# A change to a kernel

A Trainium2 kernel in raw Bass. Each change is traced through the code before it is run; then its result is given, and at the end why.

## The inputs

From the reference program:

~~~python
kernel_name = 'mk_vit_tower_cls_d1_tok_img512_r4_f48026'
~~~

The reference program's inputs, by name, type and shape:

~~~text
x: float32 [8, 512, 64, 2]
cls_tok: float32 [1, 1, 128]
L0_tok_w1: float32 [64, 8]
L0_tok_w2: float32 [64, 8]
L0_tok_w3: float32 [64, 64]
L0_tok_w4: float32 [64, 8]
L0_tok_w5: float32 [64, 8]
L0_tok_w6: float32 [64, 64]
L0_tok_w7: float32 [64, 8]
L0_tok_w8: float32 [64, 8]
L0_tok_w9: float32 [64, 64]
L0_tok_w10: float32 [64, 8]
L0_tok_w11: float32 [64, 8]
L0_tok_w12: float32 [64, 64]
L0_tok_alpha: float32 [1]
L0_tok_gamma: float32 [1]
L0_attn_Wq: float32 [128, 512]
L0_attn_Wk: float32 [128, 512]
L0_attn_rel_content_bias: float32 [1, 8, 1, 64]
L0_ffn_Wr: float32 [128, 8]
L0_ffn_br: float32 [8]
L0_ffn_W1: float32 [8, 128, 512]
L0_ffn_b1: float32 [8, 512]
L0_ffn_W2: float32 [8, 512, 128]
L0_ffn_b2: float32 [8, 128]
~~~

## The kernel

This version passes the check below. Parts that the changes do not touch are left out, as marked.

~~~python
from contextlib import ExitStack
import numpy as np
import concourse.bass as bass
from concourse import mybir
B, L, C = 8, 512, 64
D = 2 * C
DQ = C // 8
ATT = 4
H, DK = 8, 64
DV = D // H
EX, F = 8, 512
P = 128
LT = L // P
FB = F // P
LN_EPS = 1e-5
F32 = mybir.dt.float32
F32R = mybir.dt.float32r
U32 = mybir.dt.uint32
ACT = mybir.ActivationFunctionType
ALU = mybir.AluOpType
AX_X = mybir.AxisListType.X
ROWS = 32
SHIFT = 3 * DQ
VW = C + 2
TOK = B * L + B
TILE = 256
HALF = TILE // P
CAP = -(-TOK // TILE) * TILE
XROWS = EX * CAP + TILE
RW = P + 2
NT = (2 * TOK + EX * (TILE - 1)) // TILE
THR = CAP // TILE
DUMP = TOK
ZROWS = TOK + TILE
FW_B1, FW_W2, FW_B2 = F, F + FB, F + FB + F
FW = FW_B2 + D
FBUF = 3
C_ID, C_SEL, C_HALF, C_IOTA = 0, P, 3 * P, 4 * P
C_MQ, C_MK, C_ONE, C_NHALF = C_IOTA + EX, C_IOTA + EX + 1, C_IOTA + EX + 2, C_IOTA + EX + 3
C_OWN = C_NHALF + 1
C_ONES = C_OWN + ATT
C_W = C_ONES + P
R_LT, R_DOWN, R_ECAP = C_W, C_W + P, C_W + P + EX
R_THR = R_ECAP + EX
R_TRI = R_THR + THR
R_TILE = R_TRI + EX * EX
R_ID = R_TILE + NT
R_DUMP = R_ID + B * LT + 1
R_W = R_DUMP + HALF
def constants():
    c = np.zeros((P, R_W), np.float32)
    c[:, C_ID:C_ID + P] = np.eye(P)
    for h in range(H):
        for part in range(2):
            for d in range(DV):
                c[(h % 4) * 2 * DV + part * DV + d, C_SEL + (h // 4) * P + h * DV + d] = 0.5
    c[:, C_HALF:C_HALF + P] = 0.5 * np.eye(P)
    c[:, C_IOTA:C_IOTA + EX] = np.arange(EX)
    for a in range(ATT):
        r = a * ROWS
        c[r:r + ROWS, C_OWN + a] = 1.0
        c[r + DQ:r + 2 * DQ, C_MQ] = -1.0
        c[r + SHIFT + 1, C_MQ] = -1.0
        c[r + 2 * DQ:r + 3 * DQ, C_MK] = -1.0
        c[r + SHIFT:r + SHIFT + 2, C_MK] = 1.0
        c[r + SHIFT:r + SHIFT + 2, C_ONE] = 1.0
    c[:, C_NHALF] = -0.5
    c[:, C_ONES:C_ONES + P] = 1.0
    p = np.arange(P)
    c[:, R_LT:R_LT + P] = p[:, None] < p[None, :]
    c[:, R_DOWN:R_DOWN + EX] = EX - np.arange(EX)
    c[:, R_ECAP:R_ECAP + EX] = CAP * np.arange(EX)
    c[:, R_THR:R_THR + THR] = TILE * np.arange(THR) + 1
    e = np.arange(EX)
    c[:, R_TRI:R_TRI + EX * EX] = (e[None, :] <= e[:, None]).reshape(1, -1)
    c[:, R_TILE:R_TILE + NT] = np.arange(NT)
    c[:, R_ID:R_ID + B * LT] = P * np.arange(B * LT)[None, :] + p[:, None]
    c[:, R_ID + B * LT] = B * L + p
    c[:, R_DUMP:R_DUMP + HALF] = DUMP + P * np.arange(HALF)[None, :] + p[:, None]
    return c
ELEMENT_KINDS = {"exp": LT, "tanh": 4 * LT}
RING = 4
LAG = 4
W_SLOTS = {"k": 1, "q": 1, "v": 1, "max": 1, "shift": 1, "norm": 1, "exp": 1, "tanh": 1, "ft": 1, "fu": 2, "fy": 1}
M_KINDS = ("xT", "tk", "tq", "g", "mix", "yT", "logits", "rank")
def parse(text):
    steps = []
    for w in text.split():
        k = w.rstrip("0123456789") if w not in ("ln1", "ln2", "top2") else w
        steps.append((k, int(w[len(k):] or 0)))
    return steps
FIRST_HALF = parse("""
    k q v0 setup0 v1 max0 max1 max2 max3 max4 max5 max6 max7 setup1 max8 max9 max10 max11 max12 max13 max14
    max15 setup2 neg shift qshift exp0 exp1 exp2 exp3 setup3 exp4 exp5 exp6 exp7 setup4 exp8 exp9 exp10 exp11
    setup5 exp12 exp13 exp14 exp15
""")
ORDER = parse("""
    norm0 norm1 norm2 norm3 ln1 xT xp k q tk tq v0 g0 v1 g1 tanh0 max0 tanh1 tanh2 max1 tanh3 max2 g2
    tanh4 max3 tanh5 tanh6 g3 tanh7 max4 tanh8 tanh9 tanh10 tanh11 max5 tanh12 tanh13 g4 max6 max7
    tanh14 tanh15 g5 max8 tanh16 tanh17 tanh18 max9 tanh19 g6 max10 tanh20 tanh21
    tanh22 max11 tanh23 g7 tanh24 max12 max13 tanh25 tanh26 tanh27 max14 tanh28 max15
    tanh29 neg tanh30 tanh31 shift qshift mix mid exp0 exp1 exp2 ln2 exp3 exp4 exp5 exp6 yT exp7
    exp8 logits top2 exp9 exp10 exp11 exp12 rank exp13 exp14 exp15
""")
FIRST_KINDS = ("k", "q", "v", "max", "neg", "shift", "qshift", "exp")
CLASS_AT = {"tanh4": "cls0", "tanh7": "clp0 cls1", "tanh12": "cls2", "tanh14": "clp2 cls3", "tanh16": "clp3 cls4",
            "tanh19": "cls5", "tanh22": "clp5 cls6"}
def experts():
    steps = [("ft", 0), ("fu", 0), ("ft", 1)]
    for i in range(NT):
        steps += [("fu", i + 1)] * (i + 1 < NT) + [("ft", i + 2)] * (i + 2 < NT) + [("fy", i)]
    return steps
def plan():
    steps = [(k, i, 0) for k, i in FIRST_HALF]
    for b in range(B):
        for k, i in ORDER:
            if k not in FIRST_KINDS:
                steps.append((k, i, b))
            elif b + 1 < B:
                steps.append((k, i, b + 1))
            if b == B - 1:
                steps += [(ck, ci, B) for ck, ci in parse(CLASS_AT.get(f"{k}{i}", ""))]
    steps.append(("sched", 0, B))
    return steps + [(k, i, B) for k, i in experts()]
def with_uses(steps):
    out, waiting, full = [], [], []
    def use():
        nonlocal full
        u = waiting.pop(0)
        out.extend(full + [("use", u[1], u[2], u[0])])
        full = [("read", u[1], u[2], u[0])] * ((u[1] + 1) % ELEMENT_KINDS[u[0]] == 0)
        if u[0] == "exp":
            out.extend(full)
            full = []
    for s in steps:
        if s[0] in ELEMENT_KINDS:
            out.append(s)
            waiting.append(s)
            if len(waiting) > LAG:
                use()
            continue
        needs = {"norm": "exp", "mix": "tanh"}.get(s[0])
        if needs:
            while any(w[0] == needs and w[2] == s[2] for w in waiting):
                use()
            out.extend(full)
            full = []
        out.append(s)
    while waiting:
        use()
    return out + full
PLAN = with_uses(plan())
def places():
    w, e, m, nw, ne, nm = {}, {}, {}, 0, 0, 0
    for s in PLAN:
        w[s], e[s], m[s] = nw, ne, nm
        nw += W_SLOTS.get(s[0], 0)
        ne += s[0] in ELEMENT_KINDS
        nm += s[0] in M_KINDS
    return w, e, m
W_AT, E_AT, M_AT = places()
def slot(s, j=0):
    return (W_AT[s] + j) % RING
def eslot(s):
    return E_AT[s] % RING
def tile(t):
    return slice(t * P, (t + 1) * P)
def build(nc, A):
    with ExitStack() as ctx:
        def sb(name, shape, dt=F32):
            return ctx.enter_context(nc.sbuf_tensor(name, shape, dt))
        def sem(name):
            return ctx.enter_context(nc.semaphore(name))
        con = sb("con", [P, R_W])
        wqk = sb("wqk", [P, 2 * P])
        wv = sb("wv", [P, ATT * C])
        wr = sb("wr", [P, EX])
        brb = sb("brb", [P, EX])
        ag = sb("ag", [P, 2])
        biasT = sb("biasT", [DK, H])
        clsr = sb("clsr", [B, D])
        clsx = sb("clsx", [B, D])
        hc = sb("hc", [B, D])
        mh, ml = sb("mh", [P, H, P], F32R), sb("ml", [P, H, P], F32R)
        u = sb("u", [P, H])
        rreph, rrepl = sb("rreph", [P, P], F32R), sb("rrepl", [P, P], F32R)
        greph, grepl = sb("greph", [P, P], F32R), sb("grepl", [P, P], F32R)
        kc = sb("kc", [DK, H])
        cc = sb("cc", [P, 24])
        xin = sb("xin", [P, L])
        trnd = sb("trnd", [P, L], F32R)
        kz = sb("kz", [P, ATT, L], F32R)
        kk = sb("kk", [P, L], F32R)
        qs = sb("qs", [P, L], F32R)
        v1h, v1l = sb("v1h", [P, LT * ATT, VW], F32R), sb("v1l", [P, LT * ATT, VW], F32R)
        nm = sb("nm", [P, LT, P])
        e = sb("e", [P, RING, L])
        eh, el = sb("eh", [P, RING, L], F32R), sb("el", [P, RING, L], F32R)
        ot = sb("ot", [P, ATT, L])
        AT = sb("AT", [P, 2, L])
        h1 = sb("h1", [P, 2, LT, D])
        x = sb("x", [P, LT, D])
        xT, yT = sb("xT", [P, 2, L]), sb("yT", [P, L])
        xh, xl = sb("xh", [P, 2, L], F32R), sb("xl", [P, 2, L], F32R)
        vz = sb("vz", [P, 2, LT, H, P], F32R)
        gf = sb("gf", [P, L])
        gh, gl = sb("gh", [P, 2, L], F32R), sb("gl", [P, 2, L], F32R)
        tk, tq = sb("tk", [P, L]), sb("tq", [P, L])
        colc = sb("colc", [P, B])
        sm = sb("sm", [P, 160])
        rows = sb("rows", [P, 2, LT, RW])
        crows = sb("crows", [P, 2, RW])
        pr = sb("pr", [P, 2, LT, EX])
        one = sb("one", [P, 2, LT, EX])
        am = sb("am", [P, LT, EX])
        pre = sb("pre", [P, LT + 1, EX])
        rk = sb("rk", [P, LT, EX])
        rt = sb("rt", [P, 3, LT, EX])
        posu = sb("posu", [P, 2, LT], U32)
        sd = sb("sd", [1, 1024])
        sched = sb("sched", [1, 2 * NT], U32)
        fw = sb("fw", [P, FBUF, FW])
        fr = sb("fr", [P, FBUF, HALF, RW])
        fx = sb("fx", [P, 2, TILE])
        hs = sb("hs", [P, 2, FB, TILE])
        yb = sb("yb", [P, HALF, D])
        ys = sb("ys", [P, 2, HALF, D])
        blank = sb("blank", [P, HALF, RW])
        Xs = nc.dram_tensor("Xs", [XROWS, RW], F32).ap()
        fwd = nc.dram_tensor("fwd", [EX, P, FW], F32).ap()
        Z = nc.dram_tensor("Z", [ZROWS, D], F32).ap()
        W = ctx.enter_context(nc.psum_tensor("W", [P, RING, L], F32))
        AC = ctx.enter_context(nc.psum_tensor("AC", [P, 2, L], F32))
        M = ctx.enter_context(nc.psum_tensor("M", [P, L], F32))
        Y = ctx.enter_context(nc.psum_tensor("Y", [P, L], F32))
        ident = con[:, C_ID:C_ID + P]
        ones = con[:, C_ONES:C_ONES + P]
        wqT, wkT = (ot[0:DK, 2 * k:2 * k + 2, :].rearrange("p a (h d) -> p (a h) d", d=P) for k in range(2))
        m32 = (h1[:, 0, :, :], h1[:, 1, :, :])
        FIRST = ((con[:, 0:C_W], A["consts"][:, 0:C_W]), (wqk[:], A["wqk"]), (wv[:], A["wv"]))
        SMALL = ((wqT, A["wqT"]), (wkT, A["wkT"]), (wr[:], A["wr"]), (brb[:], A["brb"]), (ag[:], A["ag"]),
                 (biasT[:], A["biasT"]), (clsr[:], A["cls"]), (yT[:], A["wk"]), (con[:, C_W:R_W], A["consts"][:, C_W:R_W]))
        first_in, consts_in, xin_ready = sem("first_in"), sem("consts_in"), sem("xin_ready")
        pool_set, blank_ready, blank_done = sem("pool_set"), sem("blank_ready"), sem("blank_done")
        setup_pe, setup_dve, setup_act, setup_pool = sem("setup_pe"), sem("setup_dve"), sem("setup_act"), sem("setup_pool")
        w_ready = sem("w_ready")
        w_read = [sem(f"w_read{i}") for i in range(RING)]
        m_ready, m_read = sem("m_ready"), sem("m_read")
        parts_ready, parts_used = sem("parts_ready"), sem("parts_used")
        e_read = sem("e_read")
        t_read = [sem("t_read0"), sem("t_read1")]
        k_ready, kz_ready = sem("k_ready"), sem("kz_ready")
        rounded, shift_rows, shift_ready, v1_hi = sem("rounded"), sem("shift_rows"), sem("shift_ready"), sem("v1_hi")
        var1_ready, rstd1_ready, var2_ready, rstd2_ready = sem("var1"), sem("rstd1"), sem("var2"), sem("rstd2")
        x_ready, vz_hi, vz_ready, xp_ready = sem("x_ready"), sem("vz_hi"), sem("vz_ready"), sem("xp_ready")
        g_ready, ck_ready, col_ready = sem("g_ready"), sem("ck_ready"), sem("col_ready")
        base_done, cls_base_done = [sem("base_done0"), sem("base_done1")], sem("cls_base_done")
        row_ready, copy_ready = sem("row_ready"), sem("copy_ready")
        logits_ready, ex_ready = sem("logits_ready"), sem("ex_ready")
        route_ready, pos_ready, xs_done = sem("route_ready"), sem("pos_ready"), sem("xs_done")
        cls_pe, cls_dve, cls_act, cls_pool = sem("cls_pe"), sem("cls_dve"), sem("cls_act"), sem("cls_pool")
        sched_ready, fwd_done = sem("sched_ready"), sem("fwd_done")
        fw_in = [sem(f"fw_in{i}") for i in range(FBUF)]
        fr_in = [sem(f"fr_in{i}") for i in range(FBUF)]
        ys_ready, sc_done, out_done = sem("ys_ready"), sem("sc_done"), sem("out_done")
        chain = sem("chain")
        def wait(eng, s, k):
            if k > 0:
                eng.wait_ge(s, k)
        def wait_full(eng, s, j=0):
            wait(eng, w_ready, W_AT[s] + j + 1)
        def wait_read(eng, s, j=0, before=0):
            wait(eng, w_read[slot(s, j)], (W_AT[s] + j) // RING + 1 - before)
        def wait_e(eng, sm_, s, before=0):
            wait(eng, sm_, E_AT[s] + 1 - before)
        def wait_m(eng, s):
            wait(eng, m_ready, M_AT[s] + 1)
        def wait_m_read(eng, s, before=0):
            wait(eng, m_read, M_AT[s] + 1 - before)
        XC, BK, TCC, CCX, T1, LOGIT = 0, 1, 2, 3, 4, 5
        VAR, RSTD, MV, BN = 8, 9, 10, 12
        S_BN, S_MV, S_VE, S_RS = (0, 64), (24, 88), (32, 96), (36, 100)
        S_DEN, S_ST, S_SX, S_SB, S_R = 40, 48, 50, 52, 104
        nhalf = con[:, C_NHALF:C_NHALF + 1]
        urep, rrep, grep = tq[:, 0:P], tk[:, 0:P], tk[:, P:2 * P]
        block = ctx.enter_context(nc.Block())
        @block.sync
        def _(sp):
            for dst, src in FIRST:
                sp.dma_start(dst, src).then_inc(first_in, 16)
            sp.dma_start(xin[:], A["xT"][0]).then_inc(xin_ready, 16)
            for dst, src in SMALL:
                sp.dma_start(dst, src).then_inc(consts_in, 16)
            whole = fwd.rearrange("e p c -> p e c")
            sp.dma_start(whole[:, :, 0:F], A["w1"]).then_inc(fwd_done, 16)
            sp.dma_start(whole[:, :, FW_W2:FW_B2], A["w2"]).then_inc(fwd_done, 16)
            sp.dma_start(whole[:, :, FW_B1:FW_W2], A["b1T"].rearrange("p (e f) -> p e f", f=FB)).then_inc(fwd_done, 16)
            for ex in range(EX):
                sp.dma_start(fwd[ex, :, FW_B2:FW], A["b2"][ex:ex + 1, :].partition_broadcast(P)).then_inc(fwd_done, 16)
            sp.wait_ge(blank_ready, 1)
            for r in range(XROWS // TILE):
                sp.dma_start(Xs[r * TILE:(r + 1) * TILE, :].rearrange("(h p) c -> p h c", p=P), blank[:]
                             ).then_inc(blank_done, 16)
            def load_tile(i):
                k = i % FBUF
                if i >= FBUF:
                    wait_read(sp, ("fy", i - FBUF, B))
                ex = sp.value_load(sched[0:1, i:i + 1], min_val=0, max_val=EX - 1)
                sp.dma_start(fw[:, k, :], fwd[bass.ds(ex, 1), :, :].rearrange("a p c -> p (a c)")
                             ).then_inc(fw_in[k], 16)
                if i >= FBUF:
                    sp.wait_ge(sc_done, 16 * HALF * (i - FBUF + 1))
                row = sp.value_load(sched[0:1, NT + i:NT + i + 1], min_val=0, max_val=EX * CAP)
                sp.dma_start(fr[:, k, :, :], Xs[bass.ds(row, TILE), :].rearrange("(h p) c -> p h c", p=P)
                             ).then_inc(fr_in[k], 16)
            for s in PLAN:
                kind, i, n = s[:3]
                if kind == "v" and i == 1 and n + 1 < B:
                    wait_full(sp, s)
                    sp.dma_start(xin[:], A["xT"][n + 1]).then_inc(xin_ready, 16)
                elif kind == "mid":
                    wait_m_read(sp, ("mix", 0, n))
                    sp.dma_start(Z[n * L:(n + 1) * L, :].rearrange("(t p) d -> p t d", p=P), h1[:, n % 2, :, :]
                                 ).then_inc(base_done[n % 2], 16)
                elif kind == "cls" and i == 2:
                    sp.wait_ge(cls_dve, 2)
                    sp.dma_start(Z[B * L:B * L + B, :], hc[:]).then_inc(cls_base_done, 16)
# ... lines 328 to 341 left out
        def _(pool):
# ... lines 343 to 353 left out
            def rstd(n, k):
                wait(pool, (var1_ready, var2_ready)[k], n + 1)
                g.tensor_tensor(sm[:, S_RS[k]:S_RS[k] + LT], sm[:, S_VE[k]:S_VE[k] + LT], nhalf.to_broadcast([P, LT]),
                                ALU.pow).then_inc((rstd1_ready, rstd2_ready)[k], 1)
            def values(n):
# ... lines 359 to 361 left out
                if n >= 2:
                    wait_m(pool, ("mix", 0, n - 2))
                for lo in range(2):
                    for t in range(LT):
                        xv = x[:, t, :].rearrange("p (k q d) -> p k q d", k=2, q=4)
                        v = vz[:, n % 2, t, :, :].rearrange("p (k q) c -> p k (q c)", k=2)
                        for q in range(4):
                            at = q * P + q * 2 * DV
                            if lo:
                                ins = g.tensor_tensor(v[:, :, at + DV:at + 2 * DV], xv[:, :, q, :],
                                                      v[:, :, at:at + DV], ALU.subtract)
                            else:
                                ins = g.tensor_copy(v[:, :, at:at + DV], xv[:, :, q, :])
                    if lo:
                        ins.then_inc(vz_ready, 1)
# ... lines 377 to 379 left out
            def second_copy(n):
                wait(pool, row_ready, n + 1)
                wait(pool, xs_done, 16 * 2 * LT * n)
                g.tensor_copy(rows[:, 1, :, 0:P], rows[:, 0, :, 0:P])
                ids = con[:, R_ID + n * LT:R_ID + (n + 1) * LT]
                g.tensor_copy(rows[:, 0, :, P:P + 1].rearrange("p t c -> p (t c)").bitcast(U32), ids)
                g.tensor_copy(rows[:, 1, :, P:P + 1].rearrange("p t c -> p (t c)").bitcast(U32), ids
                              ).then_inc(copy_ready, 1)
            def scatter_rows(n):
                wait(pool, copy_ready, n + 1 + (n == B - 1))
                wait(pool, pos_ready, n + 1 + (n == B - 1))
                if n == 0:
                    pool.wait_ge(blank_done, 16 * (XROWS // TILE))
                for k in range(2):
                    for t in range(LT):
                        g.indirect_dma_start(Xs, bass.IndirectOffsetOnAxis(ap=posu[:, k, t:t + 1], axis=0),
                                             rows[:, k, t, :], None).then_inc(xs_done, 16)
            for s in PLAN:
                kind, i, n = s[:3]
                if kind == "setup" and i == 0:
                    pool.wait_ge(setup_pool, 1)
                    g.tensor_tensor(cc[0:B, RSTD:RSTD + 1], cc[0:B, VAR:VAR + 1], nhalf[0:B], ALU.pow
                                    ).then_inc(cls_pool, 1)
                elif kind == "cls" and i == 1:
                    pool.wait_ge(setup_pool, 2)
                    g.tensor_tensor(cc[0:B, RSTD:RSTD + 1], cc[0:B, VAR:VAR + 1], nhalf[0:B], ALU.pow
                                    ).then_inc(cls_pool, 1)
                elif kind == "cls" and i == 2:
                    pool.wait_ge(cls_dve, 2)
                    g.tensor_copy(crows[0:B, 1, 0:P], crows[0:B, 0, 0:P])
                    for k in range(2):
                        ins = g.tensor_copy(crows[0:B, k, P:P + 1].bitcast(U32), con[0:B, R_ID + B * LT:R_ID + B * LT + 1])
                    ins.then_inc(copy_ready, 1)
                elif kind == "cls" and i == 6:
                    pool.wait_ge(copy_ready, B)
                    pool.wait_ge(pos_ready, B)
                    for k in range(2):
                        g.indirect_dma_start(Xs, bass.IndirectOffsetOnAxis(ap=posu[0:B, k, 0:1], axis=0),
                                             crows[0:B, k, :], None).then_inc(xs_done, 16)
                elif kind == "norm" and i == LT - 1:
                    rstd(n, 0)
                elif kind == "ln1":
                    values(n)
                elif kind == "mid":
                    rstd(n, 1)
                elif kind == "ln2":
                    second_copy(n)
                elif kind == "rank":
                    scatter_rows(n)
                elif kind == "k":
# ... lines 430 to 446 left out
        def _(act):
            a = nc.scalar
            act.wait_ge(first_in, 16 * len(FIRST))
            def elements(s):
                kind = s[0]
                k, es = slot(s), eslot(s)
                fn, scale = {"exp": (ACT.Exp, float(DQ) ** -0.5), "tanh": (ACT.Tanh, 0.5)}[kind]
                wait_full(act, s)
                wait_e(act, parts_ready, s, RING)
                a.activation(e[:, es, :], W[:, k, :], fn, scale=scale)
                wait_e(act, parts_used, s, RING)
                a.activation(eh[:, es, :], W[:, k, :], fn, scale=scale).then_inc(w_read[k], 1)
            for s in PLAN:
                kind, i, n = s[:3]
                if kind == "setup" and i == 5:
                    act.wait_ge(setup_dve, 6)
                    a.activation(cc[:, TCC:TCC + 1], cc[:, LOGIT:LOGIT + 1], ACT.Tanh, scale=0.5
                                 ).then_inc(setup_act, 1)
                elif kind == "cls" and i == 4:
                    act.wait_ge(cls_dve, 4)
                    a.activation(pr[0:B, 0, 0, :], rt[0:B, 0, 0, :], ACT.Exp).then_inc(cls_act, 1)
                elif kind in ELEMENT_KINDS:
                    elements(s)
                elif kind == "read":
                    wait_e(act, parts_used, (s[3], i, n))
                    if s[3] == "exp":
                        if i // LT == 0 and n > 0:
                            wait_full(act, ("norm", LT - 1, n - 1))
                        a.copy(ot[0:C + 1, i // LT, :], Y[0:C + 1, :]).then_inc(e_read, 1)
                    else:
                        k = i // (4 * LT)
                        if n > 0:
                            wait_m(act, ("mix", 0, n - 1))
                        a.copy(AT[:, k, :], AC[:, k, :]).then_inc(t_read[k], 1)
                elif kind == "k":
# ... lines 482 to 484 left out
                elif kind == "q":
                    wait_full(act, s)
                    wait_read(act, ("k", 0, n))
                    a.copy(trnd[:], W[:, slot(s), :]).then_inc(rounded, 1)
                elif kind == "shift":
                    wait_full(act, s)
                    a.copy(trnd[:], W[:, slot(s), :]).then_inc(rounded, 1)
                elif kind == "xT":
                    wait_m(act, s)
                    wait(act, col_ready, n - 1)
                    a.activation(xT[:, n % 2, :], M[:], ACT.Identity, accum_out=sm[:, S_SX + n % 2:S_SX + n % 2 + 1]
                                 ).then_inc(m_read, 1)
                elif kind == "tk":
                    wait_m(act, s)
                    a.activation(tk[:], M[:], ACT.Tanh, scale=0.5, bias=cc[:, BK:BK + 1]).then_inc(m_read, 1)
                elif kind == "tq":
                    wait_m(act, s)
                    wait(act, col_ready, n)
                    a.activation(tq[:], M[:], ACT.Tanh, scale=0.5).then_inc(m_read, 1)
                elif kind == "g":
                    wait_m(act, s)
                    wait(act, g_ready, n * H + i)
                    a.activation(gf[:], M[:], ACT.Identity, bias=u[:, i:i + 1]).then_inc(m_read, 1)
                elif kind == "yT":
                    wait_m(act, s)
                    a.copy(yT[:], M[:]).then_inc(m_read, 1)
                elif kind == "logits":
                    wait(act, logits_ready, n + 1)
                    a.activation(pr[:, 0, :, :], rt[:, 0, :, :], ACT.Exp).then_inc(ex_ready, 1)
# ... lines 514 to 525 left out
        def _(dve):
            v = nc.vector
            links = [0]
            def link(ins):
                links[0] += 1
                ins.then_inc(chain, 1)
                dve.wait_ge(chain, links[0])
            def moments(src, tiles, r, bn, mv, ve, signal):
                for t in range(tiles):
                    ins = v.bn_stats(bn[0:r, 6 * t:6 * t + 6], src(t))
                link(ins)
                for t in range(tiles):
                    ins = v.bn_aggr(mv[0:r, 2 * t:2 * t + 2], bn[0:r, 6 * t:6 * t + 6])
                link(ins)
                v.tensor_scalar(ve[0:r, 0:tiles], mv[0:r, 1:2 * tiles:2], LN_EPS, None, ALU.add).then_inc(signal, 1)
            def normalise(src, dst, tiles, r, mv, rs):
                for t in range(tiles):
                    ins = v.tensor_scalar(dst(t), src(t), mv[0:r, 2 * t:2 * t + 1], rs[0:r, t:t + 1],
                                          ALU.subtract, ALU.mult)
                return ins
            def less_maximum(r, T, signal):
                r0_, mxs = rt[0:r, 0, 0:T, :], sm[0:r, S_R:S_R + T]
                link(v.tensor_reduce(mxs, r0_, AX_X, ALU.max))
                v.tensor_tensor(r0_, r0_, mxs.unsqueeze(2).to_broadcast([r, T, EX]), ALU.subtract
                                ).then_inc(signal, 1)
            def top2(r, T, weight):
                p1, p2 = pr[0:r, 0, 0:T, :], pr[0:r, 1, 0:T, :]
                r1_, r2_ = rt[0:r, 1, 0:T, :], rt[0:r, 2, 0:T, :]
# ... lines 554 to 557 left out
                link(v.tensor_tensor(p1, p1, den.unsqueeze(2).to_broadcast([r, T, EX]), ALU.mult))
                for k, p in enumerate((p1, p2)):
                    link(v.tensor_reduce(weight[k], p, AX_X, ALU.max))
                    link(v.tensor_tensor(r1_, p, weight[k].unsqueeze(2).to_broadcast([r, T, EX]), ALU.is_equal))
                    link(v.tensor_tensor(r1_, r1_, down, ALU.mult))
                    link(v.tensor_reduce(den, r1_, AX_X, ALU.max))
                    link(v.tensor_tensor(one[0:r, k, 0:T, :], down, den.unsqueeze(2).to_broadcast([r, T, EX]),
                                         ALU.is_equal))
                    if k == 0:
                        link(v.scalar_tensor_tensor(p2, one[0:r, 0, 0:T, :], -2.0, p1, ALU.mult, ALU.add))
                return v.tensor_tensor(am[0:r, 0:T, :], one[0:r, 0, 0:T, :], one[0:r, 1, 0:T, :], ALU.add)
            def positions(r, T):
                r4 = rt[0:r, 0:2, 0:T, :]
                pos = sm[0:r, S_R:S_R + 2 * T].rearrange("p (k t) -> p k t", k=2)
                for k in range(2):
                    ins = v.tensor_tensor(rt[0:r, k, 0:T, :], one[0:r, k, 0:T, :], rk[0:r, 0:T, :], ALU.mult)
                link(ins)
                link(v.tensor_reduce(pos, r4, AX_X, ALU.add))
                v.tensor_copy(posu[0:r, :, 0:T], pos).then_inc(pos_ready, 1)
            def ecap(r, T):
                return con[0:r, R_ECAP:R_ECAP + EX].unsqueeze(1).to_broadcast([r, T, EX])
            dve.wait_ge(first_in, 16 * len(FIRST))
            dve.wait_ge(pool_set, 1)
            def setup(k):
                if k == 0:
                    dve.wait_ge(consts_in, 16 * len(SMALL))
                    moments(lambda t: clsr[:], 1, B, cc[:, BN:BN + 6], cc[:, MV:MV + 2], cc[:, VAR:VAR + 1], setup_pool)
                    dve.wait_ge(setup_pe, 2)
                    for k in range(2):
# ... lines 587 to 590 left out
                    dve.wait_ge(cls_pool, 1)
                    normalise(lambda t: clsr[:], lambda t: clsx[:], 1, B, cc[:, MV:MV + 2], cc[:, RSTD:RSTD + 1]
                              ).then_inc(setup_dve, 1)
                elif k == 1:
# ... lines 595 to 622 left out
            def class_tokens(k):
                if k == 0:
                    v.tensor_scalar(colc[:], colc[:], cc[:, CCX:CCX + 1], 0.5, ALU.add, ALU.mult).then_inc(cls_dve, 1)
                elif k == 1:
                    dve.wait_ge(cls_pe, 1)
                    link(v.tensor_tensor(hc[:], clsr[:], Y[0:B, 0:P], ALU.add))
                    moments(lambda t: hc[:], 1, B, cc[:, BN:BN + 6], cc[:, MV:MV + 2], cc[:, VAR:VAR + 1], setup_pool)
                elif k == 2:
                    dve.wait_ge(cls_pool, 2)
                    normalise(lambda t: hc[:], lambda t: crows[0:B, 0, 0:P], 1, B, cc[:, MV:MV + 2],
                              cc[:, RSTD:RSTD + 1]).then_inc(cls_dve, 1)
                elif k == 3:
# ... lines 635 to 640 left out
                elif k == 5:
                    dve.wait_ge(cls_act, 1)
                    dve.wait_ge(xs_done, 16 * 2 * LT * (B - 1))
                    top2(B, 1, [crows[0:B, k, P + 1:P + 2] for k in range(2)]).then_inc(cls_dve, 1)
                else:
                    dve.wait_ge(cls_pe, 4)
# ... lines 647 to 678 left out
            def split(s):
                es = eslot(s)
                wait_read(dve, s)
                wait_e(dve, parts_used, s, RING)
                v.tensor_tensor(el[:, es, :], e[:, es, :], eh[:, es, :], ALU.subtract).then_inc(parts_ready, 1)
            for s in PLAN:
                kind, i, n = s[:3]
                if kind == "setup":
                    setup(i)
                elif kind == "cls":
                    class_tokens(i)
                elif kind in ELEMENT_KINDS:
# ... lines 691 to 702 left out
                elif kind == "v":
# ... lines 704 to 708 left out
                    v.tensor_tensor(v1l[:, g8, 0:C], vv, v1h[:, g8, 0:C], ALU.subtract).then_inc(w_read[slot(s)], 1)
                elif kind == "max":
                    t, at = divmod(i, ATT)
                    c0 = at * ROWS + SHIFT
                    wait_full(dve, s)
                    v.tensor_reduce(nm[:, t, c0:c0 + 1], W[:, slot(s), :], AX_X, ALU.max, negate=True
                                    ).then_inc(w_read[slot(s)], 1)
                elif kind == "neg":
                    for k in range(RING):
                        wait_read(dve, ("max", LT * ATT - 1 - k, n))
                    v.tensor_copy(nm[:, :, SHIFT + 1::ROWS], nm[:, :, SHIFT::ROWS]).then_inc(shift_ready, 1)
                elif kind == "qshift":
                    sh = ("shift", 0, n)
                    wait(dve, rounded, 3 * n + 3)
                    v.scalar_tensor_tensor(kk[:], trnd[:], con[:, C_MQ:C_MQ + 1], W[:, slot(sh), :], ALU.mult, ALU.add
                                           ).then_inc(shift_rows, 1)
                    wait(dve, shift_rows, n + 1)
                    v.tensor_tensor(qs[:], qs[:], kk[:], ALU.add).then_inc(w_read[slot(sh)], 1)
                elif kind == "norm":
                    t, h = i, h1[:, n % 2, i, :]
                    wait_full(dve, s)
# ... lines 730 to 744 left out
                    if t == LT - 1:
                        moments(lambda t: h1[:, n % 2, t, :], LT, P, sm[:, S_BN[0]:], sm[:, S_MV[0]:], sm[:, S_VE[0]:],
                                var1_ready)
                elif kind == "ln1":
                    wait(dve, rstd1_ready, n + 1)
                    normalise(lambda t: h1[:, n % 2, t, :], lambda t: x[:, t, :], LT, P, sm[:, S_MV[0]:], sm[:, S_RS[0]:]
                              ).then_inc(x_ready, 1)
                elif kind == "xp":
                    wait_m_read(dve, ("xT", 0, n))
                    link(v.tensor_copy(xh[:, n % 2, :], xT[:, n % 2, :]))
                    v.tensor_tensor(xl[:, n % 2, :], xT[:, n % 2, :], xh[:, n % 2, :], ALU.subtract).then_inc(xp_ready, 1)
                    sx, sb_ = (sm[:, k + n % 2:k + n % 2 + 1] for k in (S_SX, S_SB))
                    link(v.tensor_tensor(sb_, sx, cc[:, XC:XC + 1], ALU.add))
                elif kind == "tk":
                    wait_m_read(dve, s)
                    v.tensor_scalar(tk[:], tk[:], cc[:, XC:XC + 1], sm[:, S_SB + n % 2:S_SB + n % 2 + 1], ALU.mult, ALU.add
                                    ).then_inc(ck_ready, 1)
                elif kind == "tq":
                    wait_m_read(dve, s)
                    links[0] += 1
                    v.tensor_tensor_reduce(out=tq[:], in0=tq[:], in1=xT[:, n % 2, :], scale=1.0, scalar=0.0, op0=ALU.mult,
                                           op1=ALU.add, accum_out=sm[:, S_ST:S_ST + 1]).then_inc(chain, 1)
                    dve.wait_ge(chain, links[0])
# ... lines 768 to 771 left out
                elif kind == "g":
                    wait_m_read(dve, s)
                    if i >= 2:
                        wait_full(dve, ("tanh", (i - 1) * LT - 1, n))
                    link(v.tensor_copy(gh[:, i % 2, :], gf[:]))
                    v.tensor_tensor(gl[:, i % 2, :], gf[:], gh[:, i % 2, :], ALU.subtract).then_inc(g_ready, 1)
                elif kind == "mid":
                    wait_m(dve, ("mix", 0, n))
                    hf = h1[:, n % 2, :, :].rearrange("p t d -> p (t d)")
                    v.tensor_tensor(hf, M[:], hf, ALU.add).then_inc(m_read, 1)
                    wait_m_read(dve, ("mix", 0, n))
                    moments(lambda t: h1[:, n % 2, t, :], LT, P, sm[:, S_BN[1]:], sm[:, S_MV[1]:], sm[:, S_VE[1]:],
                            var2_ready)
                elif kind == "ln2":
                    wait(dve, rstd2_ready, n + 1)
                    wait(dve, xs_done, 16 * 2 * LT * n)
                    normalise(lambda t: h1[:, n % 2, t, :], lambda t: rows[:, 0, t, 0:P], LT, P, sm[:, S_MV[1]:],
                              sm[:, S_RS[1]:]).then_inc(row_ready, 1)
                elif kind == "logits":
                    wait_m(dve, s)
                    v.tensor_tensor(rt[:, 0, :, :], M[:, 0:LT * EX].rearrange("p (t e) -> p t e", e=EX),
                                    brb[:].unsqueeze(1).to_broadcast([P, LT, EX]), ALU.add).then_inc(m_read, 1)
                    wait_m_read(dve, s)
                    less_maximum(P, LT, logits_ready)
                elif kind == "top2":
                    wait(dve, ex_ready, n + 1)
                    if n == B - 1:
                        dve.wait_ge(xs_done, 16 * (2 * LT * n + 2))
                    link(top2(P, LT, [rows[:, k, :, P + 1] for k in range(2)]))
                    for t in range(LT):
                        ins = v.tensor_tensor(pre[:, t + 1, :], pre[:, t, :], am[:, t, :], ALU.add)
                        if t < LT - 1:
                            link(ins)
                    ins.then_inc(route_ready, 1)
                elif kind == "rank":
                    wait_m(dve, s)
                    if n == B - 1:
# ... lines 809 to 832 left out
        def _(pe):
            mm, tr = nc.tensor.matmul, nc.tensor.transpose
            def setup(k):
# ... lines 836 to 847 left out
                elif k == 2:
                    pe.wait_ge(setup_dve, 3)
                    for h in range(H):
                        ins = mm(M[0:DK, h:h + 1], yT[:, h * DK:(h + 1) * DK], cc[:, XC:XC + 1], start=True, stop=True)
                    ins.then_inc(setup_pe, 1)
                elif k == 3:
# ... lines 854 to 879 left out
            def three(out, a, b, start, stop):
                mm(out, a[0], b[0], start=start, stop=False)
                mm(out, a[0], b[1], start=False, stop=False)
                return mm(out, a[1], b[0], start=False, stop=stop)
            def use(s):
                kind, i, n = s
                es = eslot(s)
                wait_e(pe, parts_ready, s)
                h, l_ = eh[:, es, :], el[:, es, :]
                if kind == "exp":
                    at, t = divmod(i, LT)
                    if t == 0:
                        wait(pe, e_read, ATT * n + at)
                    g = t * ATT + at
                    ins = three(Y[0:C + 1, :], (v1h[:, g, 0:C + 1], v1l[:, g, 0:C + 1]), (h, l_), t == 0, t == LT - 1)
                else:
# ... lines 896 to 904 left out
            for s in PLAN:
                kind, i, n = s[:3]
                if kind == "use":
                    use((s[3], i, n))
                    continue
                for j in range(W_SLOTS.get(kind, 0)):
                    wait_read(pe, s, j, before=1)
                if kind in W_SLOTS:
# ... lines 913 to 927 left out
                elif kind == "v":
                    for k in range(2):
                        ins = mm(w[:, k * ATT * C:(k + 1) * ATT * C], xin[:, tile(2 * i + k)], wv[:], start=True, stop=True)
                    ins.then_inc(w_ready, 1)
                elif kind == "max":
                    t, at = divmod(i, ATT)
                    if i == 0:
                        wait(pe, kz_ready, n + 1)
                        wait_read(pe, ("q", 0, n))
                    mm(w, qs[:, tile(t)], kz[:, at, :], start=True, stop=True).then_inc(w_ready, 1)
                elif kind == "shift":
                    wait(pe, shift_ready, n + 1)
                    for t in range(LT):
                        ins = mm(w[:, tile(t)], nm[:, t, :], ident, start=True, stop=True)
                    ins.then_inc(w_ready, 1)
                elif kind == "exp":
                    at, t = divmod(i, LT)
                    if i == 0:
                        wait_read(pe, ("shift", 0, n))
                        wait_read(pe, ("v", 1, n))
                    mm(w, kz[:, at, tile(t)], qs[:], start=True, stop=True).then_inc(w_ready, 1)
                elif kind == "norm":
                    wait(pe, e_read, ATT * (n + 1))
                    for at in range(ATT):
                        ins = tr(w[:, at * (C + 1):(at + 1) * (C + 1)], ot[0:C + 1, at, tile(i)], ident[0:C + 1, 0:C + 1])
                    ins.then_inc(w_ready, 1)
                elif kind == "xT":
                    wait(pe, x_ready, n + 1)
                    for t in range(LT):
                        ins = tr(M[:, tile(t)], x[:, t, :], ident)
                    ins.then_inc(m_ready, 1)
                elif kind == "tk":
                    wait(pe, xp_ready, n + 1)
                    three(M[:], (rreph[:], rrepl[:]), xa, True, True).then_inc(m_ready, 1)
                elif kind == "tq":
                    three(M[:], (greph[:], grepl[:]), xa, True, True).then_inc(m_ready, 1)
                elif kind == "g":
                    three(M[:], (mh[:, i, :], ml[:, i, :]), xa, True, True).then_inc(m_ready, 1)
                elif kind == "tanh":
                    h, t = divmod(i, LT)
                    wait(pe, g_ready, n * H + h + 1)
                    three(w, (xa[0][:, tile(t)], xa[1][:, tile(t)]), (gh[:, h % 2, :], gl[:, h % 2, :]), True, True
                          ).then_inc(w_ready, 1)
                elif kind == "mix":
                    for k in range(2):
                        wait(pe, t_read[k], n + 1)
                    wait(pe, ck_ready, n + 1)
                    for t in range(LT):
                        mm(M[:, tile(t)], AT[:, 0, tile(t)], con[:, C_SEL:C_SEL + P], start=True, stop=False)
                        mm(M[:, tile(t)], AT[:, 1, tile(t)], con[:, C_SEL + P:C_SEL + 2 * P], start=False, stop=False)
                        ins = mm(M[:, tile(t)], tk[:, tile(t)], con[:, C_HALF:C_HALF + P], start=False, stop=True)
                    ins.then_inc(m_ready, 1)
                elif kind == "yT":
                    wait(pe, row_ready, n + 1)
                    for t in range(LT):
                        ins = tr(M[:, tile(t)], rows[:, 0, t, 0:P], ident)
                    ins.then_inc(m_ready, 1)
                elif kind == "logits":
                    wait_m_read(pe, ("yT", 0, n))
                    for t in range(LT):
                        ins = mm(M[:, t * EX:(t + 1) * EX], yT[:, tile(t)], wr[:], start=True, stop=True)
                    ins.then_inc(m_ready, 1)
                elif kind == "rank":
                    wait(pe, route_ready, n + 1)
                    own = pre[:].rearrange("p t e -> p (t e)")
# ... lines 993 to 1018 left out
def kernel(**inputs):
# ... lines 1020 to 1023 left out
    def tok(k):
        return i[f"L0_tok_w{k}"]
    wqk, wv = np.zeros((D, 2 * P), f4), np.zeros((D, ATT * C), f4)
    for a, (q, k, v, sq, sk) in enumerate(((1, 2, 3, 0, 0), (4, 5, 6, 0, 1), (7, 8, 9, 1, 1), (10, 11, 12, 1, 0))):
        for rep in range(3):
            c0 = a * ROWS + rep * DQ
            wqk[sq * C:(sq + 1) * C, c0:c0 + DQ] = tok(q)
            wqk[sk * C:(sk + 1) * C, P + c0:P + c0 + DQ] = tok(k)
        wv[sk * C:(sk + 1) * C, a * C:(a + 1) * C] = tok(v)
    xT = i["x"].transpose(0, 3, 2, 1).reshape(B, D, L)
    Wq, Wk = i["L0_attn_Wq"], i["L0_attn_Wk"]
    W1, W2, b1, b2 = i["L0_ffn_W1"], i["L0_ffn_W2"], i["L0_ffn_b1"], i["L0_ffn_b2"]
    arrays = {
# ... lines 1037 to 1048 left out
        "biasT": i["L0_attn_rel_content_bias"].reshape(H, DK).T,
        "cls": np.broadcast_to(i["cls_tok"].reshape(1, D), (B, D)),
        "xT": np.concatenate([xT, xT[-1:]]),
        "w1": W1.transpose(1, 0, 2),
        "w2": W2.reshape(EX, FB, P, D).transpose(2, 0, 1, 3).reshape(P, EX, F),
# ... lines 1054 to 1056 left out
    A = {k: nc.dram_tensor(f"in_{k}", a.shape, F32, kind="ExternalInput").ap() for k, a in arrays.items()}
    A["out"] = nc.dram_tensor("out_0", (B, L + 1, D), F32, kind="ExternalOutput").ap()
    build(nc, A)
    r = _run(nc, [{f"in_{k}": a for k, a in arrays.items()}], core_ids=[0])
    return r.results[0]["out_0"]
~~~

## The check

Each version is built for the chip and then run in the instruction-level simulator with its race detector on. The run must end, and the outputs must be finite and agree with the reference within bounds. A version can fail by a data race, a semaphore race, a deadlock, NaN or inf, wrong values, a read of memory that it has not written, or a refusal by the build. The simulator fills memory that was never written with NaN and refuses most reads of bytes that still belong to an earlier tile.

## Change 1, to the kernel above

~~~diff
--- before.py
+++ after.py
@@ -92,34 +92,48 @@
 FIRST_HALF = parse("""
     k q v0 setup0 v1 max0 max1 max2 max3 max4 max5 max6 max7 setup1 max8 max9 max10 max11 max12 max13 max14
     max15 setup2 neg shift qshift exp0 exp1 exp2 exp3 setup3 exp4 exp5 exp6 exp7 setup4 exp8 exp9 exp10 exp11
-    setup5 exp12 exp13 exp14 exp15
+    setup5 exp12 exp13 exp14 exp15 norm0 norm1 norm2 norm3 ln1 xT xp
 """)
-ORDER = parse("""
-    norm0 norm1 norm2 norm3 ln1 xT xp k q tk tq v0 g0 v1 g1 tanh0 max0 tanh1 tanh2 max1 tanh3 max2 g2
-    tanh4 max3 tanh5 tanh6 g3 tanh7 max4 tanh8 tanh9 tanh10 tanh11 max5 tanh12 tanh13 g4 max6 max7
-    tanh14 tanh15 g5 max8 tanh16 tanh17 tanh18 max9 tanh19 g6 max10 tanh20 tanh21
-    tanh22 max11 tanh23 g7 tanh24 max12 max13 tanh25 tanh26 tanh27 max14 tanh28 max15
-    tanh29 neg tanh30 tanh31 shift qshift mix mid exp0 exp1 exp2 ln2 exp3 exp4 exp5 exp6 yT exp7
-    exp8 logits top2 exp9 exp10 exp11 exp12 rank exp13 exp14 exp15
+TOKENS = parse("""
+    k q v0 v1 max0 max1 max2 max3 max4 max5 max6 max7 max8 max9 max10 max11 max12 max13 max14 max15 neg shift qshift
+    exp0 exp1 exp2 exp3 exp4 exp5 exp6 exp7 exp8 exp9 exp10 exp11 exp12 exp13 exp14 exp15
+    norm0 norm1 norm2 norm3 ln1 xT xp
 """)
-FIRST_KINDS = ("k", "q", "v", "max", "neg", "shift", "qshift", "exp")
-CLASS_AT = {"tanh4": "cls0", "tanh7": "clp0 cls1", "tanh12": "cls2", "tanh14": "clp2 cls3", "tanh16": "clp3 cls4",
-            "tanh19": "cls5", "tanh22": "clp5 cls6"}
+HEADS = parse("""
+    tk tq g0 g1 tanh0 tanh1 tanh2 tanh3 g2 tanh4 tanh5 tanh6 tanh7 g3 tanh8 tanh9 tanh10 tanh11
+    g4 tanh12 tanh13 tanh14 tanh15 g5 tanh16 tanh17 tanh18 tanh19 g6 tanh20 tanh21 tanh22 tanh23
+    g7 tanh24 tanh25 tanh26 tanh27 tanh28 tanh29 tanh30 tanh31 mix
+""")
+ROUTE = parse("mid ln2 yT logits top2 rank")
+CLASS = parse("cls0 clp0 cls1 cls2 clp2 cls3 clp3 cls4 cls5 clp5 cls6")
+LENGTH = {"k": 1.0, "q": 1.0, "v": 1.2, "max": 0.7, "neg": 1.0, "shift": 1.0, "qshift": 2.0, "exp": 1.2, "norm": 2.0,
+          "ln1": 4.0, "xT": 2.0, "xp": 2.0, "tk": 0.7, "tq": 1.0, "g": 1.0, "tanh": 1.2, "mix": 3.0, "mid": 4.0,
+          "ln2": 4.0, "yT": 2.0, "logits": 3.0, "top2": 5.0, "rank": 3.0, "cls": 3.0, "clp": 1.0}
 def experts():
     steps = [("ft", 0), ("fu", 0), ("ft", 1)]
     for i in range(NT):
         steps += [("fu", i + 1)] * (i + 1 < NT) + [("ft", i + 2)] * (i + 2 < NT) + [("fy", i)]
     return steps
+def weave(*streams):
+    timed = []
+    for k, (steps, n, start, end) in enumerate(streams):
+        total, at = sum(LENGTH[s[0]] for s in steps), 0.0
+        for s in steps:
+            timed.append((start + (end - start) * at / total, k, (*s, n)))
+            at += LENGTH[s[0]]
+    return [s for _, _, s in sorted(timed, key=lambda x: x[:2])]
 def plan():
     steps = [(k, i, 0) for k, i in FIRST_HALF]
     for b in range(B):
-        for k, i in ORDER:
-            if k not in FIRST_KINDS:
-                steps.append((k, i, b))
-            elif b + 1 < B:
-                steps.append((k, i, b + 1))
-            if b == B - 1:
-                steps += [(ck, ci, B) for ck, ci in parse(CLASS_AT.get(f"{k}{i}", ""))]
+        streams = [(HEADS, b, 0.0, 1.0)]
+        if b + 1 < B:
+            streams.append((TOKENS, b + 1, 0.0, 0.97))
+        if b > 0:
+            streams.append((ROUTE, b - 1, 0.0, 0.5))
+        if b == B - 1:
+            streams.append((CLASS, B, 0.1, 0.9))
+        steps += weave(*streams)
+    steps += [(k, i, B - 1) for k, i in ROUTE]
     steps.append(("sched", 0, B))
     return steps + [(k, i, B) for k, i in experts()]
 def with_uses(steps):
~~~

### Trace

1. The diff, hunk by hunk.
- `FIRST_HALF` gains `norm0..norm3 ln1 xT xp` for n=0. It touches W slots, `h1[:,0]`, `x`, `xT[:,0]`, `xh`/`xl`, M, `m_ready`/`m_read`.
- `ORDER`, `FIRST_KINDS`, `CLASS_AT` go. `TOKENS`, `HEADS`, `ROUTE`, `CLASS` and `LENGTH` replace them.
- `weave` merges streams by fractional time, ties broken by stream index.
- `plan` weaves, in round b, HEADS(b), TOKENS(b+1), ROUTE(b-1), and CLASS in the last round, then appends ROUTE(B-1). `W_AT`, `E_AT` and `M_AT` follow from the new PLAN. No engine body changes.

2. The range of W slots. `places()` recomputes the indices from PLAN, and PE waits with `wait_read(pe, s, j, before=1)` before a slot is reused. Indices and issue order agree by construction. What matters is whether, on each engine, a step's producer stands early enough in the same PLAN.

3. Round 0 by hand. The HEADS total is 0.7+1+8+38.4+3 = 51.1, so mix(0) stands at 48.1/51.1 = 0.941. The TOKENS total is 1+1+2.4+11.2+1+1+2+19.2+8+4+2+2 = 54.8, scaled by 0.97. ln1(1) is at 46.8/54.8·0.97 = 0.828, xT(1) at 0.899, xp(1) at 0.935. So xT(1) and xp(1) precede mix(0), and mix(0) is the last step of round 0.

4. M indices: xT(0)=0, tk(0)=1, tq(0)=2, g0..g7=3..10, xT(1)=11, mix(0)=12. Readers: ACT increments `m_read` for xT, tk, tq and g. For mix the only printed increment is in the DVE's mid: `v.tensor_tensor(hf, M[:], hf, ALU.add).then_inc(m_read, 1)`. After everything ACT can read in round 0, `m_read` stands at 12, and the read for mix(0) is owed by mid(0).

5. Does round 0 reach its end? The DVE's g2 waits `wait_full(dve, ("tanh", 3, 0))`, and tanh3 precedes g2 in HEADS. g3 waits for tanh7, again earlier. `values(1)` has no mix wait because n<2. ACT's xT(1) waits `col_ready` at 0, which is no wait. `mix` needs `t_read` from the reads that `with_uses` flushes before it. The printed lines close round 0 without a cycle.

6. Where is mid(0) placed now? In round 1 the streams are HEADS(1) at k=0, TOKENS(2) at k=1 and ROUTE(0) at k=2, all starting at 0.0. The first step of each gets time exactly 0.0, and `sorted(timed, key=lambda x: x[:2])` breaks the tie by k. The order is therefore tk(1), k(2), mid(0). In the old ORDER `mix mid` were adjacent, so no M step ever stood between them. Can tk(1) complete before mid(0)?

7. M index of tk(1) is 13. The DVE walks PLAN and meets tk(1) first: `wait_m_read(dve, s)` becomes `dve.wait_ge(m_read, 14)`. Increments available before mid(0) are 12 (indices 0..11) plus one for ACT's read of tk(1), so 13. The fourteenth is mix(0)'s, which sits in mid(0), later in the DVE's own instruction stream. The DVE's stream does not pass its wait.

8. Could a later M read supply the missing count? Next is tq(1), index 14, read by ACT after `wait_m` for 15. PE has one M buffer `[P, L]`. The line holding back an M write until the earlier one was read is in the omitted lines 913 to 927. With such a guard, PE stops at tk(1) wanting `m_read` 13 while it is 12, so ACT never reads tk(1) either. PE waits for the DVE, ACT waits for PE, and the DVE waits for ACT's increment and its own later one.

9. If no guard were there, PE's tk(1) would overwrite mix(0)'s sums in M before mid(0) reads them, and tq's increment would fill in for mix's. That would be a race and wrong data, not a pass. A one-bank accumulator written by ten M steps in a row and drained by two engines needs that guard, and `wait_m_read(..., before=0)` carries an otherwise unused `before` parameter in the printed lines. The guarded reading is the one the code supports.

10. A correction to consider: does `with_uses` move mid? It appends non-element steps in place and only inserts `use`/`read` entries. Nothing there increments `m_read`, so the order tk(1), mid(0) stays in PLAN for all engines.

11. Remaining places, briefly. `norm(n+1)` writes `h1[:, (n+1) % 2]`, the buffer ROUTE(n-1) uses. ROUTE ends by 0.5 of the round and norm(n+1) starts near 0.69, so DVE program order puts mid and ln2 first. The Z DMA's `base_done` wait would be in the omitted norm lines. `values(n)` waits for mix(n-2), which is earlier. `crows` and `pos_ready` counts in the last round depend on partly omitted code. None of these is reached.

12. Weighing. The cycle lies at the first steps of round 1: the DVE needs `m_read` 14 for tk(1), and that count includes an increment it would issue itself at mid(0), two steps later. It does not depend on timing, and every later round has the same tie. The forecast is that the kernel stops there with PE, ACT and DVE waiting on each other. A race on M is the lesser alternative, only if the unseen guard is absent.

Verdict before the run: it deadlocks (chance of passing: 3 in 100).

### Result

The version deadlocked.

~~~text
DeadlockException: Deadlock detected!
simulate(): machine quiescent with 16 timeline(s) still parked — deadlock:
  Core 0: ACT waits for PE, PE waits for ACT.
  Core 0: ACT is stuck at I-2787 (Activation, kernel.py:513): m_ready (Sem115) is 13 and must b
~~~

## Trying a fix

Steps 6 to 8 found it: `tk` of batch 1 precedes `mid` of batch 0. ACT's `m_ready` of 13 counts `mix` as its last write; the needed count is cut off. The repair must put `mid` first, so ROUTE goes first among the tied streams.

~~~diff
--- before.py
+++ after.py
@@ -130,5 +130,5 @@
             streams.append((TOKENS, b + 1, 0.0, 0.97))
         if b > 0:
-            streams.append((ROUTE, b - 1, 0.0, 0.5))
+            streams.insert(0, (ROUTE, b - 1, 0.0, 0.5))
         if b == B - 1:
             streams.append((CLASS, B, 0.1, 0.9))
~~~

At the tie `mid` now takes the first place, directly after `mix`, so the DVE reads M and raises `m_read` to 13 before `tk` needs it. In the last round `rank` stands at 0.429, before `cls3` at 0.452, so the shared routing scratch and `pos_ready` counts keep their order. The remaining risk is a hazard in left-out lines now that ROUTE overlaps HEADS and TOKENS; a pass is likelier. Chance of passing: 77 in 100.

The patched version passed the check.

The pass confirms the order: `mid(b-1)` ahead of `tk(b)` lets all rounds end, and the simulator reported no race (not run on a chip). The patch cures the fault and keeps the weave; at the same tie it also puts `mid(b-1)` ahead of `k(b+1)`, which M does not require. `mix` still follows `xT`, the M step of TOKENS, only by 0.941 against 0.899, through `LENGTH`; another weighting could place that step between `mix` and `mid`.

## Why change 1 failed

The rule is the code's own: every engine walks one PLAN in order, and M reads are counted by PLAN index, so an engine must not wait, directly or through another engine, for a count that includes an increment which it issues only later in PLAN. Here `mid(0)`, which reads `mix(0)`'s sums, has to stand before the DVE's wait in `tk(1)`. The first kernel was protected by `mix mid` standing adjacent in `ORDER`. A chip would hang too, since its waits are the same and the Trainium skill's hang page lists unsatisfiable semaphore waits as a cause (not run).

The trace in hindsight. The forecast was right. Steps 6 and 7 decided it, and they hold. Recounted, HEADS totals 51.1, TOKENS 54.8, and `mix(0)` at 0.941 follows `xp(1)` at 0.935. Steps 8 and 9 rested on the left-out lines 913 to 927 for PE's guard; `m_ready` at 13 supports it, since PE had not completed `tk(1)`. That speaks against the race alternative of step 9. The message as shown names only ACT and PE; that the increment PE lacks is the DVE's in `mid(0)` follows from the printed lines and from the patch. Step 11's left-out `base_done` and class-token waits were not settled by the first run, which ended in round 1; the patched version contains them and passed.

To carry over. When a hand-ordered plan is replaced by a merge of streams, check where the step that drains a shared buffer falls, ties at a round boundary included: it must stand in its engine's stream before any wait of that engine that needs its increment, directly or through other engines.
